# A change to a kernel

A Trainium2 kernel in raw Bass. Each change is traced through the code before it is run; then its result is given, and at the end why.

## The inputs

From the reference program:

~~~python
kernel_name = 'mk_audio_tower_d1_tok_audfeat1024_r4_b59509'
~~~

The reference program's inputs, by name, type and shape:

~~~text
x: float32 [64, 1, 750]
L0_tok_w1: float32 [32, 1, 15]
L0_tok_b1: float32 [32]
L0_tok_w2: float32 [64, 32, 7]
L0_tok_b2: float32 [64]
L0_tok_w3: float32 [256, 64, 9]
L0_tok_b3: float32 [256]
L0_tok_w4: float32 [256, 8, 3]
L0_tok_b4: float32 [256]
L0_tok_w5: float32 [256, 256, 1]
L0_tok_b5: float32 [256]
L0_tok_rope_freqs: float32 [8]
L0_tok_norm_w: float32 [256]
L0_attn_w_qkv: float32 [256, 3072]
L0_attn_w_out: float32 [1024, 256]
L0_attn_b_out: float32 [256]
L0_attn_ln_gamma: float32 [256]
L0_attn_ln_beta: float32 [256]
L0_ffn_Wg: float32 [256, 8]
L0_ffn_W1: float32 [8, 256, 512]
L0_ffn_W2: float32 [8, 512, 256]
~~~

## The kernel

This version passes the check below. Parts that the changes do not touch are left out, as marked.

~~~python
from contextlib import ExitStack
import concourse.bass as bass
from concourse import mybir
F32 = mybir.dt.float32
F32R = mybir.dt.float32r
BF16 = mybir.dt.bfloat16
ALU = mybir.AluOpType
ACT = mybir.ActivationFunctionType
AX = mybir.AxisListType
P = 128
CLIPS = 64
FRAMES = 5
DIM = 256
KC = DIM // P
HEADS, HEAD_DIM = 32, 32
INNER = HEADS * HEAD_DIM
HC = INNER // P
EXPERTS, HIDDEN = 8, 512
HK = HIDDEN // P
Q4 = 4
GROUP_CLIPS = 6
GT = GROUP_CLIPS * FRAMES
GROUPS = -(-CLIPS // GROUP_CLIPS)
STACKS = -(-GROUPS // Q4)
SLOTS = STACKS * P
TOK = GROUPS * GT
FULL_GROUPS = CLIPS // GROUP_CLIPS
REST_CLIPS = CLIPS - FULL_GROUPS * GROUP_CLIPS
C1, K1, S1, PAD1 = 32, 15, 8, 7
PER = 4
WINDOW = S1 * (PER - 1) + K1
L1 = 94
BLOCKS = 24
# ... lines 34 to 36 left out
PAIRS = (K3 + 1) // 2
H2_COLS = PAD3 + L2 + 1
BANK = 512
C1_STEP = BANK // CLIPS
C_PARTS = BLOCKS // C1_STEP
PAIR_COUNT = HC // 2
UNITS = STACKS * PAIR_COUNT
DEPTH = 3
SCOLS = 2 * GT
PROJ_BANK = 4
SHARED_PV = 3
OUT_BANK = (7, 7, 0)
TURN_BANK = (3, 2, 7)
UP_BANK = (1, 2, 3, 0)
WARM = (5, 3, 10, 3, 0, 3)
RAW_SLOTS, SPLIT_SLOTS = 4, 3
ECOLS = KC * HIDDEN + HK * DIM
PIECES = 4
PIECE = ECOLS // PIECES
SCALE = float(HEAD_DIM) ** -0.5
PI = 3.14159265358979
TWO_PI_HI, TWO_PI_MID, TWO_PI_LO = 6.28125, 1.9353071693331003e-03, 1.025271e-11
ROUNDER = 12582912.0
LN_EPS, RMS_EPS, ATT_EPS, TOP_EPS = 1e-5, 1e-8, 1e-6, 1e-8
COL_B1, COL_B2, COL_B3, COL_B4, COL_FRAME, COL_FREQ, COL_PHASE, COL_SIGN, SMALL = 0, 1, 2, 4, 6, 7, 39, 71, 103
ROW_NORM, ROW_BOUT, ROW_GAMMA, ROW_BETA, ROW_B5, ROWS = range(6)
def unit_of(u):
    s, p = divmod(u, PAIR_COUNT)
    return s, p, min(Q4, GROUPS - Q4 * s)
def build(nc, xw, small, w2, w3, w45, rows, consts, w_qkv, w_out, W1, W2, out):
    with ExitStack() as ctx:
        def sb(name, shape, dt=F32, life=ctx):
            return life.enter_context(nc.sbuf_tensor(name, shape, dt))
        def sem(name):
            return ctx.enter_context(nc.semaphore(name))
# ... lines 72 to 80 left out
        raw = sb("raw", [P, RAW_SLOTS, ECOLS])
# ... lines 82 to 91 left out
        exp_hi = sb("exp_hi", [P, SPLIT_SLOTS, ECOLS], F32R)
        exp_lo = sb("exp_lo", [P, SPLIT_SLOTS, ECOLS], F32R)
# ... lines 94 to 99 left out
        relu = sb("relu", [P, 2, TOK])
# ... lines 101 to 127 left out
        xT_hi = sb("xT_hi", [P, KC, SLOTS], F32R)
        xT_lo = sb("xT_lo", [P, KC, SLOTS], F32R)
# ... lines 130 to 145 left out
        ps = ctx.enter_context(nc.psum_tensor("ps", [P, 8, BANK], F32))
# ... lines 147 to 167 left out
        raw_low_pool = sem("raw_low_pool")
# ... lines 169 to 171 left out
        s_sum, s_inv, s_norm, s_turn = sem("s_sum"), sem("s_inv"), sem("s_norm"), sem("s_turn")
        pv_mm, att_high, att_low, att_zero = sem("pv_mm"), sem("att_high"), sem("att_low"), sem("att_zero")
        out_mm, out_bias = sem("out_mm"), sem("out_bias")
        ln_scaled, hb_ready = sem("ln_scaled"), sem("hb_ready")
        raw_high, raw_low = sem("raw_high"), sem("raw_low")
        gate_mm, g_step, g_exp, comb_ready = sem("gate_mm"), sem("g_step"), sem("g_exp"), sem("comb_ready")
        up_mm, relu_done, sq_done = sem("up_mm"), sem("relu_done"), sem("sq_done")
        hid_high, hid_low = sem("hid_high"), sem("hid_low")
        down_mm, mixed = sem("down_mm"), sem("mixed")
        stored = sem("stored")
        def v(s, *halves):
            return ("project", [("v", s, half) for half in halves])
        def qk(p, first=0, end=4):
            return ("project", [(kind, hc) for hc in (2 * p, 2 * p + 1) for kind in "qk"][first:end])
        plan = [v(0, 0), ("turn 1", 1), v(0, 1), ("turn 1", 2), qk(0),
                ("scores", 0), qk(1),
                ("scores", 1), qk(2),
                ("scores", 2), qk(3, 0, 2), ("pv", 0), qk(3, 2, 4),
                ("scores", 3), v(1, 0), ("pv", 1), v(1, 1),
# ... lines 191 to 199 left out
        items = [it for what, some in plan if what == "project" for it in some]
        item_at = {it: i for i, it in enumerate(items)}
        def done_before(kind, step):
            return sum(what == kind for what, _ in plan[:plan.index(step)])
        piece_order = [4, 5, 0, 2, 1, 3]
        DVE_LOW = 4
        def piece_of(it):
            if it[0] == "v":
                return 4 + it[2]
            return (0 if it[0] == "q" else 2) + it[1] // 4
        split_after = {u: [] for u in range(UNITS)}
        for n in range(PIECES * (1 + SPLIT_SLOTS)):
            split_after[n if n < PIECES else PIECES + 1 + (n - PIECES) * 7 // 12].append(divmod(n, PIECES))
        POOL_SPLITS = 3
        def low_split(j, pieces):
            if j == POOL_SPLITS:
                return raw_low_pool, pieces
            return raw_low, PIECES * (j if j < POOL_SPLITS else j - 1) + pieces
        def steps_of(u):
            at = plan.index(("scores", u))
            end = plan.index(("scores", u + 1)) if u + 1 < UNITS else len(plan)
            return plan[at + 1:end]
        def moving(x, kc, first=0, end=GROUPS):
            return x[:, kc, :].rearrange("p (g t) -> p g t", t=32)[:, first:end, 0:GT]
        def down_at(e, s):
            if e == EXPERTS - 1:
                return ps[:, (6, 7, 0)[s], 0:DIM]
            return ps[:, 4 + 2 * (e % 2) + s // 2, DIM * (s % 2):DIM * (s % 2) + DIM]
        def pads(x):
            g = x.rearrange("p n (g t) -> p n g t", t=32)
            return g[:, :, 0:GROUPS, GT:], g[:, :, GROUPS, :]
        def product(pe, dst, pairs):
            for i, ((w_hi, w_lo), (x_hi, x_lo)) in enumerate(pairs):
                pe.matmul(dst, w_hi, x_hi, start=(i == 0), stop=False)
                pe.matmul(dst, w_hi, x_lo, start=False, stop=False)
                last = pe.matmul(dst, w_lo, x_hi, start=False, stop=(i == len(pairs) - 1))
            return last
        def att_copy(dst, u):
            s, p, quads = unit_of(u)
            base = 0 if u < SHARED_PV else PROJ_BANK
            d = dst[:, 2 * p:2 * p + 2, P * s:P * (s + 1)].rearrange("p c (q i) -> p q c i", q=Q4)
            a = ps[:, base:base + Q4, 0:SCOLS].rearrange("p q (c t) -> p q c t", t=GT)
            return d[:, 0:quads, :, 0:GT], a[:, 0:quads]
        block = ctx.enter_context(nc.Block())
        @block.sync
        def _(sp):
            for c in range(C_PARTS):
                a = slice(P + BANK * c if c else 0, P + BANK * (c + 1))
                sp.dma_start(xw_s[:, a], xw[:, a]).then_inc(ld_x[c], 16)
                if c == 0:
                    sp.dma_start(small_s[:], small).then_inc(ld_small, 16)
            sp.dma_start(w2_s[:], w2).then_inc(ld_w2, 16)
            sp.dma_start(w3_s[:], w3).then_inc(ld_w3, 16)
            qkv_v = w_qkv.rearrange("(k p) n -> p k n", p=P)
            def load_qkv(some):
                for i in some:
                    a = slice(BANK * i, BANK * (i + 1))
                    sp.dma_start(qkv_raw[:, :, a], qkv_v[:, :, a]).then_inc(ld_qkv[i], 16)
            load_qkv(piece_order[0:2])
            sp.dma_start(w45_s[:], w45).then_inc(ld_w45, 16)
            sp.dma_start(rows_s[:].rearrange("p a b -> p (a b)"), rows.broadcast_to([P, ROWS * DIM])).then_inc(ld_rows, 16)
            load_qkv(piece_order[2:6])
            sp.dma_start(consts_s[:], consts).then_inc(ld_consts, 16)
            sp.wait_ge(conv5_mm, STACKS)
            for j in range(EXPERTS + 1):
                slot = j % RAW_SLOTS
                if j >= RAW_SLOTS:
                    sp.wait_ge(raw_high, PIECES * (j - RAW_SLOTS + 1))
                    sp.wait_ge(*low_split(j - RAW_SLOTS, PIECES))
                if j == 0:
                    sp.dma_start(raw[:, slot, :].rearrange("p (k d) -> p k d", k=HC),
                                 w_out.rearrange("(k p) d -> p k d", p=P)).then_inc(ld_raw[slot], 32)
                    continue
                e = j - 1
                sp.dma_start(raw[:, slot, 0:KC * HIDDEN].rearrange("p (k n) -> p k n", k=KC),
                             W1[e].rearrange("(k p) n -> p k n", p=P)).then_inc(ld_raw[slot], 16)
                sp.dma_start(raw[:, slot, KC * HIDDEN:].rearrange("p (k n) -> p k n", k=HK),
                             W2[e].rearrange("(k p) n -> p k n", p=P)).then_inc(ld_raw[slot], 16)
            out_rows = out.rearrange("b t d -> (b t) d")
            for g in range(GROUPS):
                s, q = divmod(g, Q4)
                sp.wait_ge(mixed, STACKS * (EXPERTS - 1) + s + 1)
                n = min(GT, CLIPS * FRAMES - GT * g)
                sp.dma_start(out_rows[GT * g:GT * g + n, :], h[32 * q:32 * q + n, s, :]).then_inc(stored, 16)
            sp.wait_ge(stored, 16 * GROUPS)
        @block.tensor
        def _(pe):
            def keep_warm(n, bank, columns=BANK):
                for _ in range(n):
                    pe.matmul(ps[:, bank, 0:columns], zeros[:, 0:P], zeros[:, 0:columns], start=True, stop=True)
            pe.wait_ge(zeros_ready, 1)
            keep_warm(WARM[0], 7)
            for c in range(C_PARTS):
                pe.wait_ge(ld_x[c], 16)
# ... lines 294 to 298 left out
            for c in range(C_PARTS):
                pe.wait_ge(conv1_act, c + 1)
                for b in range(2):
                    at = (C1_STEP * c + b) * CLIPS
                    mm = pe.matmul(ps[0:C2, 3 + c, :], w2_s[:, b, :], h1[:, at:at + BANK], start=(b == 0), stop=(b == 1))
                mm.then_inc(conv2_mm, 1)
            keep_warm(WARM[1], 7)
            pe.wait_ge(ld_w3, 16)
# ... lines 307 to 309 left out
            for m in range(KC):
                for j in range(PAIRS):
                    k = P if 2 * j + 1 < K3 else C2
                    x = h2[0:k, 2 * j:2 * j + S3 * (FRAMES - 1) + 1:S3, :]
                    mm = pe.matmul(ps[:, 6 + m, 0:FRAMES * CLIPS], w3_s[0:k, j, P * m:P * (m + 1)], x,
                                   start=(j == 0), stop=(j == PAIRS - 1))
                mm.then_inc(conv3_mm, 1)
            pe.wait_ge(ld_w45, 16)
            for m in range(KC):
                pe.wait_ge(conv3_act, m + 1)
                for j in range(3):
                    mm = pe.matmul(ps[:, m, 0:FRAMES * CLIPS], w4_s[:, m, j, :], h3[:, m, j:j + FRAMES, :],
                                   start=(j == 0), stop=(j == 2))
                mm.then_inc(conv4_mm, 1)
            pe.wait_ge(const_ready, 1)
            pe.wait_ge(ld_rows, 16)
# ... lines 326 to 328 left out
            for s in range(STACKS):
                for k in range(KC):
                    mm = pe.matmul(ps[:, 2 + s, 0:DIM], h4[:, k, P * s:P * (s + 1)], w5_s[:, k, :],
                                   start=False, stop=(k == KC - 1))
                mm.then_inc(conv5_mm, 1)
            def turn(n, s, bank):
                pe.wait_ge(xn_ready, STACKS * n + s + 1)
                for k in range(KC):
                    mm = pe.transpose(ps[:, bank, P * k:P * (k + 1)], xn[:, s, P * k:P * (k + 1)], ident_s)
                mm.then_inc(xT_mm, 1)
            def split_ready(n):
                pe.wait_ge(xT_high, n)
                pe.wait_ge(xT_low, n)
            def project(some):
                for it in some:
                    i = item_at[it]
                    piece = piece_order.index(piece_of(it)) + 1
                    pe.wait_ge(qkv_high, piece)
                    if piece <= DVE_LOW:
                        pe.wait_ge(qkv_low, piece)
                    else:
                        pe.wait_ge(qkv_low_pool, piece - DVE_LOW)
# ... lines 351 to 388 left out
            def pv(u):
                s, p, quads = unit_of(u)
                pe.wait_ge(s_turn, u + 1)
                if p == 0:
                    pe.wait_ge(proj_out, item_at[("v", s, 1)] + 1)
                if quads == Q4 and done_before("out", ("pv", u)):
                    pe.wait_ge(out_bias, done_before("out", ("pv", u)))
                if u < SHARED_PV:
                    pe.wait_ge(s_shift, done_before("scores", ("pv", u)))
                elif u == SHARED_PV:
                    pe.wait_ge(proj_out, len(items))
                else:
                    pe.wait_ge(att_high, u)
                    pe.wait_ge(att_low, u)
                base = 0 if u < SHARED_PV else PROJ_BANK
                for hcl in range(2):
                    for b in range(Q4):
                        head = 4 * (2 * p + hcl) + b
                        for q in range(quads):
                            mm = pe.matmul(ps[32 * b:32 * b + 32, base + q, GT * hcl:GT * (hcl + 1)],
                                           v_s[32 * q:32 * q + GT, s, 32 * head:32 * head + 32],
                                           probT[32 * q:32 * q + GT, u % DEPTH, 2 * b + hcl, 0:GT],
                                           start=True, stop=True)
                mm.then_inc(pv_mm, 1)
            def out_project(s):
                pe.wait_ge(att_high, PAIR_COUNT * (s + 1))
                pe.wait_ge(att_low, PAIR_COUNT * (s + 1))
                if s == 0:
                    pe.wait_ge(raw_high, PIECES)
                    pe.wait_ge(raw_low, PIECES)
                if s < STACKS - 1:
                    with_quad_3 = min(done_before("pv", ("out", s)), (GROUPS // Q4) * PAIR_COUNT)
                    pe.wait_ge(att_high, with_quad_3)
                    pe.wait_ge(att_low, with_quad_3)
                else:
                    pe.wait_ge(s_shift, UNITS)
                a = slice(P * s, P * (s + 1))
                product(pe, ps[:, OUT_BANK[s], 0:DIM],
                        [((att_hi[:, hc, a], att_lo[:, hc, a]), (wout_hi[:, hc, :], wout_lo[:, hc, :]))
                         for hc in range(HC)]).then_inc(out_mm, 1)
            pe.wait_ge(ld_consts, 16)
            keep_warm(WARM[2], 7)
# ... lines 431 to 433 left out
            for what, arg in plan:
# ... lines 435 to 447 left out
                    pv(arg)
                elif what == "turn 2":
                    if arg == 0:
                        pe.wait_ge(s_shift, UNITS)
                    turn(1, arg, TURN_BANK[arg])
                elif what == "out":
                    out_project(arg)
            def up(e, first=0, end=GROUPS):
                pe.wait_ge(raw_high, PIECES * (e + 1) + PIECES // 2)
                pe.wait_ge(*low_split(e + 1, PIECES // 2))
                slot = e % SPLIT_SLOTS
                for m in range(HK):
                    n = HK * e + m
                    if n >= 4 and first == 0:
                        pe.wait_ge(relu_done, n - 3)
                    if n == 3:
                        pe.wait_ge(out_bias, STACKS)
                    pairs = []
                    for k in range(KC):
                        at = k * HIDDEN + P * m
                        pairs.append(((exp_hi[:, slot, at:at + P], exp_lo[:, slot, at:at + P]),
                                      (moving(xT_hi, k, first, end), moving(xT_lo, k, first, end))))
                    mm = product(pe, ps[:, UP_BANK[n % 4], GT * first:GT * end], pairs)
                    if end == GROUPS:
                        mm.then_inc(up_mm, 1)
            def gate(s):
                a = slice(P * s, P * (s + 1))
                product(pe, ps[:, 6, EXPERTS * s:EXPERTS * (s + 1)],
                        [((xT_hi[:, k, a], xT_lo[:, k, a]), (gate_hi[:, k, :], gate_lo[:, k, :]))
                         for k in range(KC)]).then_inc(gate_mm, 1)
            def down(e):
                pe.wait_ge(hid_high, HK * (e + 1))
                pe.wait_ge(hid_low, HK * (e + 1))
                if e >= 2:
                    pe.wait_ge(mixed, STACKS * (e - 1))
                pe.wait_ge(raw_high, PIECES * (e + 2))
                pe.wait_ge(*low_split(e + 1, PIECES))
                slot = e % SPLIT_SLOTS
                for s in range(STACKS):
                    pairs = []
                    for k in range(HK):
                        at = KC * HIDDEN + k * DIM
                        n = HK * (e % 2) + k
                        pairs.append(((hid_hi[:, n, P * s:P * (s + 1)], hid_lo[:, n, P * s:P * (s + 1)]),
                                      (exp_hi[:, slot, at:at + DIM], exp_lo[:, slot, at:at + DIM])))
                    product(pe, down_at(e, s), pairs).then_inc(down_mm, 1)
            split_ready(STACKS + 2)
            up(0, 0, 2 * Q4)
# ... lines 496 to 512 left out
        def _(act):
            b1 = small_s[:, COL_B1:COL_B1 + 1]
            act.wait_ge(ld_small, 16)
            for c in range(C_PARTS):
                act.wait_ge(conv1_mm, c + 1)
                at, n = (C1_STEP * c + 1) * CLIPS, BANK
                if c == C_PARTS - 1:
                    n = BANK - CLIPS
                    act.activation(h1[0:64, at + n:at + BANK], ps[0:64, c, n:BANK], ACT.Gelu, bias=b1[0:64, :])
                act.activation(h1[:, at:at + n], ps[:, c, 0:n], ACT.Gelu, bias=b1).then_inc(conv1_act, 1)
            act.wait_ge(pad_zero, 2)
            for c in range(C_PARTS):
# ... lines 525 to 535 left out
            for m in range(KC):
# ... lines 537 to 543 left out
                act.activation(dst[:, FULL_GROUPS, 0:REST_CLIPS * FRAMES].rearrange("p (b t) -> p b t", t=FRAMES),
                               src[:, full:CLIPS, :], ACT.Gelu, bias=bias).then_inc(conv4_act, 1)
            for s in range(STACKS):
                act.wait_ge(conv5_mm, s + 1)
                act.activation(x5[:, s, :], ps[:, 2 + s, 0:DIM], ACT.Gelu).then_inc(conv5_act, 1)
            for s in range(STACKS):
                act.wait_ge(rope_y, s + 1)
                act.activation(xn[:, s, :], ropa[:, s, :], ACT.Square, accum_out=ssq[:, s:s + 1]).then_inc(squares, 1)
            def turned(n, s, bank):
                act.wait_ge(xT_mm, STACKS * n + s + 1)
                src = ps[:, bank, 0:KC * P].rearrange("p (k i) -> p k i", k=KC)
                act.activation(xT_hi[:, :, P * s:P * (s + 1)], src, ACT.Copy).then_inc(xT_high, 1)
            def copy_out(some):
                for it in some:
                    i = item_at[it]
                    act.wait_ge(proj_mm, i + 1)
                    bank = PROJ_BANK + i % 4
                    if it[0] == "v":
                        dst, src = v_s[:, it[1], BANK * it[2]:BANK * (it[2] + 1)], ps[:, bank, :]
                    else:
                        dst, src = (qT if it[0] == "q" else kT)[:, it[1], :], ps[:, bank, 0:TOK]
                    act.activation(dst, src, ACT.Copy).then_inc(proj_out, 1)
            def exponentials(u):
                act.wait_ge(s_shift, u + 1)
                e = prob[:, u % DEPTH, :, 0:GT]
                act.activation(e, e, ACT.Exp, scale=SCALE).then_inc(s_exp, 1)
            def attended(u):
                act.wait_ge(pv_mm, u + 1)
                if u == 0:
                    act.wait_ge(att_zero, 1)
                dst, src = att_copy(att_hi, u)
                act.activation(dst, src, ACT.Copy).then_inc(att_high, 1)
            def split(j, piece):
                act.wait_ge(ld_raw[j % RAW_SLOTS], 32 * (j // RAW_SLOTS + 1))
                if j >= 1:
                    if j <= SPLIT_SLOTS:
                        act.wait_ge(proj_mm, len(items))
                    else:
                        act.wait_ge(down_mm, STACKS * (j - SPLIT_SLOTS))
                a = slice(PIECE * piece, PIECE * (piece + 1))
                dst = wout_hi[:].rearrange("p k d -> p (k d)") if j == 0 else exp_hi[:, (j - 1) % SPLIT_SLOTS, :]
                act.activation(dst[:, a], raw[:, j % RAW_SLOTS, a], ACT.Copy).then_inc(raw_high, 1)
            def follow(steps):
                for what, arg in steps:
                    if what == "project":
                        copy_out(arg)
                    elif what == "turn 1":
                        turned(0, arg, arg)
                    elif what == "pv":
                        attended(arg)
                    elif what == "turn 2":
                        turned(1, arg, TURN_BANK[arg])
# ... lines 596 to 601 left out
                    split(j, piece)
            turned(1, 2, TURN_BANK[2])
            for e in range(EXPERTS):
                for m in range(HK):
                    n = HK * e + m
                    act.wait_ge(up_mm, n + 1)
                    if n >= 2:
                        act.wait_ge(sq_done, n - 1)
                        act.wait_ge(hid_high, n - 1)
                    act.activation(relu[:, n % 2, :], ps[:, UP_BANK[n % 4], 0:TOK], ACT.Relu).then_inc(relu_done, 1)
                    act.wait_ge(relu_done, n + 1)
                    if e >= 2:
                        act.wait_ge(down_mm, STACKS * (e - 1))
                    if n == 0:
                        act.wait_ge(pad_zero, 5)
                    dst = hid_hi[:, n % (2 * HK), :].rearrange("p (g t) -> p g t", t=32)[:, 0:GROUPS, 0:GT]
                    act.activation(dst, relu[:, n % 2, :].rearrange("p (g t) -> p g t", t=GT), ACT.Square)\
                       .then_inc(hid_high, 1)
                if e == 0:
# ... lines 621 to 626 left out
        def _(pool):
            pool.memset(h1[:, 0:CLIPS], 0.0).then_inc(pad_zero, 1)
            pool.memset(h2[:, 0:PAD3, :], 0.0)
            pool.memset(h2[:, PAD3 + L2 - 1:, :], 0.0).then_inc(pad_zero, 1)
            pool.memset(h3[:, :, 0:FRAMES + 2:FRAMES + 1, :], 0.0).then_inc(pad_zero, 1)
            pool.memset(h4[:], 0.0).then_inc(pad_zero, 1)
            pool.memset(ones_s[:], 1.0).then_inc(const_ready, 1)
# ... lines 634 to 642 left out
            n_root = [0]
            def inverse_root(kind, s, src, scale, eps):
                pool.tensor_scalar(var[:, kind, s:s + 1], src, scale, eps, ALU.mult, ALU.add).then_inc(rstd_var, 1)
                n_root[0] += 1
                pool.wait_ge(rstd_var, n_root[0])
                pool.tensor_tensor(rstd[:, kind, s:s + 1], var[:, kind, s:s + 1], power[:, 0:1], ALU.pow)\
                    .then_inc(root[kind], 1)
            def rms_root(s):
                pool.wait_ge(squares, s + 1)
                inverse_root(0, s, ssq[:, s:s + 1], 1.0 / DIM, RMS_EPS)
            def ln_root(kind, s):
                pool.wait_ge(mv_ready[kind], s + 1)
                inverse_root(kind, s, mv[:, kind - 1, s, 1:2], 1.0, ATT_EPS if kind == 2 else LN_EPS)
            rms_root(0)
            ln_root(1, 0)
            rms_root(1)
            ln_root(1, 1)
            rms_root(2)
            ln_root(1, 2)
            pool.wait_ge(ld_consts, 16)
            pool.tensor_copy(maskq_s[:], maskq_f)
            pool.tensor_copy(maskk_s[:], maskk_f).then_inc(const_ready, 1)
            pool.wait_ge(qkv_low, DVE_LOW)
            pool.wait_ge(qkv_low_pool, len(piece_order) - DVE_LOW)
            for x in (att_hi, att_lo):
                for pad in pads(x[:].bitcast(F32)):
                    ms = pool.memset(pad, 0.0)
            ms.then_inc(att_zero, 1)
            for s in range(STACKS):
                pool.tensor_tensor(hb[:, s, :], h[:, s, :], rows_s[:, ROW_BETA, :], ALU.add).then_inc(hb_ready, 1)
            def normed(u):
                pool.wait_ge(s_inv, u + 1)
                e = prob[:, u % DEPTH, :, 0:GT]
                pool.tensor_tensor(e, e, ssum[:, u % DEPTH, :, None].broadcast_to([P, Q4 * 2, GT]), ALU.mult)\
                    .then_inc(s_norm, 1)
            def split(piece):
                a = slice(PIECE * piece, PIECE * (piece + 1))
                slot = (POOL_SPLITS - 1) % SPLIT_SLOTS
                pool.wait_ge(raw_high, PIECES * POOL_SPLITS + piece + 1)
                pool.tensor_tensor(exp_lo[:, slot, a], raw[:, POOL_SPLITS % RAW_SLOTS, a],
                                   exp_hi[:, slot, a].bitcast(F32), ALU.subtract).then_inc(raw_low_pool, 1)
            for u in range(UNITS):
                if u:
                    normed(u - 1)
                for what, arg in steps_of(u):
                    if what == "out" and arg < STACKS - 1:
                        ln_root(2, arg)
                    elif what == "residual":
                        ln_root(3, arg)
                    elif what == "finish":
                        normed(arg)
                for j, piece in split_after[u]:
                    if j == POOL_SPLITS and u < UNITS - 1:
                        split(piece)
            pool.wait_ge(pv_mm, UNITS)
            for x in (hid_hi, hid_lo):
                for pad in pads(x[:].bitcast(F32)):
                    ms = pool.memset(pad, 0.0)
            ms.then_inc(pad_zero, 1)
            for j, piece in split_after[UNITS - 1]:
                if j == POOL_SPLITS:
                    split(piece)
            ln_root(2, 2)
            ln_root(3, 2)
            for n in range(HK * EXPERTS):
                pool.wait_ge(relu_done, n + 1)
                if n >= 2:
                    pool.wait_ge(hid_low, n - 1)
                pool.tensor_tensor(sq[:, n % 2, :], relu[:, n % 2, :], relu[:, n % 2, :], ALU.mult).then_inc(sq_done, 1)
        @block.vector
        def _(dve):
            dve.memset(zeros[:], 0.0).then_inc(zeros_ready, 1)
            dve.memset(h1[64:P, BLOCKS * CLIPS:], 0.0).then_inc(end_zero, 1)
            dve.wait_ge(ld_small, 16)
            phase = small_s[:, COL_PHASE:COL_PHASE + 32]
            n_angle = [0]
            def angle_step(ins):
                n_angle[0] += 1
                ins.then_inc(angle, 1)
                dve.wait_ge(angle, n_angle[0])
# ... lines 723 to 732 left out
            def round_qkv(n):
                a = slice(BANK * piece_order[n], BANK * (piece_order[n] + 1))
                dve.wait_ge(ld_qkv[piece_order[n]], 16)
                dve.tensor_copy(qkv_hi[:, :, a], qkv_raw[:, :, a]).then_inc(qkv_high, 1)
            def rest_qkv(n):
                a = slice(BANK * piece_order[n], BANK * (piece_order[n] + 1))
                dve.wait_ge(qkv_high, n + 1)
                dve.tensor_tensor(qkv_lo[:, :, a], qkv_raw[:, :, a], qkv_hi[:, :, a].bitcast(F32), ALU.subtract)\
                   .then_inc(qkv_low, 1)
            def up_half(c):
                dve.wait_ge(conv2_act, c + 1)
                at = PAD3 + C1_STEP * c
                dve.tensor_copy(h2[C2:P, at - 1:at - 1 + C1_STEP, :], h2[0:C2, at:at + C1_STEP, :]).then_inc(conv2_up, 1)
            dve.wait_ge(pad_zero, 2)
            round_qkv(0)
# ... lines 748 to 762 left out
            def rope_products(s):
                dve.wait_ge(conv5_act, s + 1)
                x, a, b = (t[:, s, :].rearrange("p (h d) -> p h d", d=16) for t in (x5, ropa, ropb))
                dve.tensor_tensor(a, x, cos_b, ALU.mult).then_inc(rope_part, 1)
                for i in range(2):
                    dve.tensor_tensor(b[:, :, i::2], x[:, :, 1 - i::2], sin_b[:, :, i::2], ALU.mult).then_inc(rope_part, 1)
            def rope_sum(s):
                dve.wait_ge(rope_part, 3 * (s + 1))
                dve.tensor_tensor(ropa[:, s, :], ropa[:, s, :], ropb[:, s, :], ALU.add).then_inc(rope_y, 1)
            def rms(s):
                dve.wait_ge(rope_y, s + 1)
                dve.wait_ge(root[0], s + 1)
                dve.scalar_tensor_tensor(out=h[:, s, :], in0=ropa[:, s, :], scalar=rstd[:, 0, s:s + 1],
                                         in1=rows_s[:, ROW_NORM, :], op0=ALU.mult, op1=ALU.mult).then_inc(h_ready, 1)
            def moments(kind, s, src, ready, count):
                dve.wait_ge(ready, count)
                dve.bn_stats(stats[:, s, :], src[:, s, :]).then_inc(stat_ready[kind], 1)
                dve.wait_ge(stat_ready[kind], s + 1)
                dve.bn_aggr(mv[:, kind - 1, s, :], stats[:, s, :]).then_inc(mv_ready[kind], 1)
            def normalize(kind, s):
                dve.wait_ge(root[kind], s + 1)
                dve.wait_ge(mv_ready[kind], s + 1)
                dve.tensor_scalar(xn[:, s, :], h[:, s, :], mv[:, kind - 1, s, 0:1], rstd[:, kind, s:s + 1],
                                  ALU.subtract, ALU.mult).then_inc(xn_ready, 1)
            def turned(n, s, bank):
                dve.wait_ge(xT_high, STACKS * n + s + 1)
                a = slice(P * s, P * (s + 1))
                src = ps[:, bank, 0:KC * P].rearrange("p (k i) -> p k i", k=KC)
                dve.tensor_tensor(xT_lo[:, :, a], src, xT_hi[:, :, a].bitcast(F32), ALU.subtract).then_inc(xT_low, 1)
            dve.wait_ge(ld_rows, 16)
            for s in (0, 1):
                rope_products(s)
                rope_sum(s)
            rms(0)
            moments(1, 0, h, h_ready, 1)
            rope_products(2)
            rope_sum(2)
            rms(1)
            normalize(1, 0)
            moments(1, 1, h, h_ready, 2)
            rms(2)
            turned(0, 0, 0)
            moments(1, 2, h, h_ready, 3)
            normalize(1, 1)
            normalize(1, 2)
            turned(0, 1, 1)
            turned(0, 2, 2)
            dve.tensor_copy(gate_hi[:], gate_s).then_inc(gate_split, 1)
            dve.wait_ge(gate_split, 1)
            dve.tensor_tensor(gate_lo[:], gate_s, gate_hi[:].bitcast(F32), ALU.subtract).then_inc(gate_split, 1)
            def top(u):
                dve.wait_ge(score_mm, u + 1)
                src = ps[:, 0:Q4, 0:SCOLS].rearrange("p b (c t) -> p b c t", t=GT)
                dve.tensor_reduce(smax[:, u % DEPTH].rearrange("p (b c) -> p b c", b=Q4), src, AX.X, ALU.max).then_inc(s_max, 1)
            def shift(u):
                dve.wait_ge(s_max, u + 1)
                if u == 0:
                    dve.wait_ge(prob_zero, 1)
                if u >= DEPTH:
                    dve.wait_ge(s_turn, u - DEPTH + 1)
                src = ps[:, 0:Q4, 0:SCOLS].rearrange("p b (c t) -> p b c t", t=GT)
                m = smax[:, u % DEPTH].rearrange("p (b c) -> p b c", b=Q4)
                dst = prob[:, u % DEPTH].rearrange("p (b c) t -> p b c t", b=Q4)[:, :, :, 0:GT]
                dve.tensor_tensor(dst, src, m[:, :, :, None].broadcast_to([P, Q4, 2, GT]), ALU.subtract).then_inc(s_shift, 1)
            def sums(u):
                dve.wait_ge(s_exp, u + 1)
                dve.tensor_reduce(ssum[:, u % DEPTH], prob[:, u % DEPTH, :, 0:GT], AX.X, ALU.add).then_inc(s_sum, 1)
            def inverse(u):
                dve.wait_ge(s_sum, u + 1)
                dve.reciprocal(ssum[:, u % DEPTH], ssum[:, u % DEPTH]).then_inc(s_inv, 1)
            def turn_probs(u):
                dve.wait_ge(s_norm, u + 1)
                if u >= DEPTH:
                    dve.wait_ge(pv_mm, u - DEPTH + 1)
                dve.transpose(probT[:, u % DEPTH].rearrange("p c t -> p (c t)"),
                              prob[:, u % DEPTH].rearrange("p c t -> p (c t)")).then_inc(s_turn, 1)
            def attended(u):
                dve.wait_ge(att_high, u + 1)
                (dst, src), (hi, _) = att_copy(att_lo, u), att_copy(att_hi, u)
                dve.tensor_tensor(dst, src, hi.bitcast(F32), ALU.subtract).then_inc(att_low, 1)
            def split(j, piece):
                dve.wait_ge(raw_high, PIECES * j + piece + 1)
                a = slice(PIECE * piece, PIECE * (piece + 1))
                if j == 0:
                    dst, hi = wout_lo[:].rearrange("p k d -> p (k d)"), wout_hi[:].rearrange("p k d -> p (k d)")
                else:
                    dst, hi = exp_lo[:, (j - 1) % SPLIT_SLOTS, :], exp_hi[:, (j - 1) % SPLIT_SLOTS, :]
                dve.tensor_tensor(dst[:, a], raw[:, j % RAW_SLOTS, a], hi[:, a].bitcast(F32), ALU.subtract)\
                   .then_inc(raw_low, 1)
            def biased(s):
                dve.wait_ge(out_mm, s + 1)
                dve.tensor_tensor(x5[:, s, :], ps[:, OUT_BANK[s], 0:DIM], rows_s[:, ROW_BOUT, :], ALU.add)\
                   .then_inc(out_bias, 1)
                moments(2, s, x5, out_bias, s + 1)
            def residual(s):
                dve.wait_ge(mv_ready[2], s + 1)
                dve.scalar_tensor_tensor(out=ropa[:, s, :], in0=x5[:, s, :], scalar=mv[:, 1, s, 0:1],
                                         in1=rows_s[:, ROW_GAMMA, :], op0=ALU.subtract, op1=ALU.mult).then_inc(ln_scaled, 1)
                dve.wait_ge(ln_scaled, s + 1)
                dve.wait_ge(root[2], s + 1)
                dve.wait_ge(hb_ready, s + 1)
                dve.scalar_tensor_tensor(out=h[:, s, :], in0=ropa[:, s, :], scalar=rstd[:, 2, s:s + 1],
                                         in1=hb[:, s, :], op0=ALU.mult, op1=ALU.add).then_inc(h_ready, 1)
                moments(3, s, h, h_ready, STACKS + s + 1)
            for u in range(UNITS):
                top(u)
                if u >= 1:
                    sums(u - 1)
                shift(u)
                if u >= 1:
                    inverse(u - 1)
                if u >= 1:
                    turn_probs(u - 1)
                for what, arg in steps_of(u):
                    if what == "pv":
                        attended(arg)
                    elif what == "out" and arg < STACKS - 1:
                        biased(arg)
                    elif what == "residual":
                        residual(arg)
                    elif what == "normalize":
                        normalize(3, arg)
                    elif what == "turn 2":
                        turned(1, arg, TURN_BANK[arg])
                    elif what == "finish":
                        sums(arg)
                        inverse(arg)
                        turn_probs(arg)
                for j, piece in split_after[u]:
                    if j != POOL_SPLITS:
                        split(j, piece)
            biased(2)
            residual(2)
            normalize(3, 2)
            turned(1, 2, TURN_BANK[2])
            def gate():
                n_gate = [0]
                def step(ins):
                    n_gate[0] += 1
                    ins.then_inc(g_step, 1)
                    dve.wait_ge(g_step, n_gate[0])
                def wide(x):
                    return x[:, :, None].broadcast_to([P, STACKS, EXPERTS])
                dve.wait_ge(gate_mm, STACKS)
                step(dve.tensor_copy(logit[:].rearrange("p s e -> p (s e)"), ps[:, 6, 0:STACKS * EXPERTS]))
                step(dve.tensor_reduce(gmax[:], logit[:], AX.X, ALU.max))
                step(dve.tensor_tensor(logit[:], logit[:], wide(gmax), ALU.subtract))
                dve.wait_ge(g_exp, 1)
                step(dve.tensor_reduce(gsum[:], logit[:], AX.X, ALU.add))
                step(dve.reciprocal(gsum[:], gsum[:]))
                probs = gprob[:, :, 0:EXPERTS]
                step(dve.tensor_tensor(probs, logit[:], wide(gsum), ALU.mult))
                for s in range(STACKS):
                    step(dve.max(gtop[:, s, :], gprob[:, s, 0:EXPERTS]))
                step(dve.tensor_copy(gfind[:, :, 0:2], gtop[:, :, 0:2]))
                for s in range(STACKS):
                    step(dve.match_replace(gleft[:, s, :], gfind[:, s, :], gprob[:, s, :], -2.0))
                step(dve.tensor_tensor(comb[:], gleft[:, :, 0:EXPERTS], probs, ALU.not_equal))
                step(dve.tensor_tensor(comb[:], comb[:], probs, ALU.mult))
                step(dve.tensor_tensor(gsum[:], gtop[:, :, 0], gtop[:, :, 1], ALU.add))
                step(dve.tensor_scalar(gsum[:], gsum[:], TOP_EPS, None, ALU.add))
                step(dve.reciprocal(gsum[:], gsum[:]))
                dve.tensor_tensor(comb[:], comb[:], wide(gsum), ALU.mult).then_inc(comb_ready, 1)
            def low_parts(e):
                for m in range(HK):
                    n = HK * e + m
                    dve.wait_ge(sq_done, n + 1)
                    dve.wait_ge(hid_high, n + 1)
                    if n == 0:
                        dve.wait_ge(pad_zero, 5)
                    hi, lo = (x[:, n % (2 * HK), :].rearrange("p (g t) -> p g t", t=32)[:, 0:GROUPS, 0:GT]
                              for x in (hid_hi, hid_lo))
                    dve.tensor_tensor(lo, sq[:, n % 2, :].rearrange("p (g t) -> p g t", t=GT), hi.bitcast(F32),
                                      ALU.subtract).then_inc(hid_low, 1)
            def mix(e):
                for s in range(STACKS):
                    dve.wait_ge(down_mm, STACKS * e + (s if e == EXPERTS - 1 else max(s, 1)) + 1)
                    if e:
                        dve.wait_ge(mixed, STACKS * (e - 1) + s + 1)
                    dve.scalar_tensor_tensor(out=h[:, s, :], in0=down_at(e, s), scalar=comb[:, s, e:e + 1], in1=h[:, s, :],
                                             op0=ALU.mult, op1=ALU.add).then_inc(mixed, 1)
            low_parts(0)
            gate()
# ... lines 946 to 953 left out
_OUT = ((CLIPS, FRAMES, DIM), "float32")
def kernel(**inputs):
# ... lines 956 to 969 left out
    slot = np.arange(P)
# ... lines 971 to 973 left out
    small[:, COL_SIGN:COL_SIGN + 32] = np.concatenate([np.ones(16, f), np.tile(np.array([-1.0, 1.0], f), 8)])
# ... lines 975 to 979 left out
    small[:, COL_B1] = np.tile(a["L0_tok_b1"], PER)
# ... lines 981 to 983 left out
    small[:, COL_FREQ:COL_FREQ + 32] = np.tile(np.repeat(a["L0_tok_rope_freqs"], 2), 2)
# ... lines 985 to 987 left out
        at = PER - PAD2 + j
# ... lines 989 to 996 left out
        first = o % P // per_group * per_group
# ... lines 998 to 1010 left out
    for name, value in arrays.items():
        sent[f"in_{name}"] = np.ascontiguousarray(value)
        args.append(nc.dram_tensor(f"in_{name}", value.shape, mybir.dt.from_np(value.dtype), kind="ExternalInput").ap())
    out = nc.dram_tensor("out_tokens", _OUT[0], mybir.dt.from_np(np.dtype(_OUT[1])), kind="ExternalOutput").ap()
# ... lines 1015 to 1017 left out
~~~

## The check

Each version is built for the chip and then run in the instruction-level simulator with its race detector on. The run must end, and the outputs must be finite and agree with the reference within bounds. A version can fail by a data race, a semaphore race, a deadlock, NaN or inf, wrong values, a read of memory that it has not written, or a refusal by the build. The simulator fills memory that was never written with NaN and refuses most reads of bytes that still belong to an earlier tile. The race detector takes semaphore waits and drains, with what follows from them, as order. Queue order serves between TensorE's matmuls and transposes, except in the row-tile case below; on another engine it does not order a compute instruction's write after an earlier compute instruction's read, whatever the distance. It also counts as data races, when nothing orders them, two engines on one PSUM bank and 32-partition quadrant, reads included; two matmuls from different row tiles of one tiling mode into one bank and quadrant; and two Pool instructions in which different Q7 cores both read or both write the same 16 partitions, the cores being counted from each operand's start partition. A wait on an engine's compute instruction covers its earlier compute instructions. Most reads of SBUF or PSUM bytes last written under another tensor's name are refused, padding included.

## Change 1, to the kernel above

~~~diff
--- before.py
+++ after.py
@@ -48,7 +48,8 @@
 OUT_BANK = (7, 7, 0)
 TURN_BANK = (3, 2, 7)
 UP_BANK = (1, 2, 3, 0)
-WARM = (5, 3, 10, 3, 0, 3)
+WARM = (5, 3, 24, 12, 4, 4)
+POOL_STORES = (1,)
 RAW_SLOTS, SPLIT_SLOTS = 4, 3
 ECOLS = KC * HIDDEN + HK * DIM
 PIECES = 4
@@ -178,7 +179,7 @@
         up_mm, relu_done, sq_done = sem("up_mm"), sem("relu_done"), sem("sq_done")
         hid_high, hid_low = sem("hid_high"), sem("hid_low")
         down_mm, mixed = sem("down_mm"), sem("mixed")
-        stored = sem("stored")
+        stored, stored_pool = sem("stored"), sem("stored_pool")
         def v(s, *halves):
             return ("project", [("v", s, half) for half in halves])
         def qk(p, first=0, end=4):
@@ -209,12 +210,12 @@
             return (0 if it[0] == "q" else 2) + it[1] // 4
         split_after = {u: [] for u in range(UNITS)}
         for n in range(PIECES * (1 + SPLIT_SLOTS)):
-            split_after[n if n < PIECES else PIECES + 1 + (n - PIECES) * 7 // 12].append(divmod(n, PIECES))
-        POOL_SPLITS = 3
-        def low_split(j, pieces):
-            if j == POOL_SPLITS:
-                return raw_low_pool, pieces
-            return raw_low, PIECES * (j if j < POOL_SPLITS else j - 1) + pieces
+            split_after[n if n < PIECES else PIECES + 1 + (n - PIECES) // 2].append(divmod(n, PIECES))
+        def for_pool(j, piece):
+            return 1 <= j <= SPLIT_SLOTS and piece % 2 == 1
+        def low_count(j, pieces, of_pool):
+            order = [divmod(n, PIECES) for n in range(PIECES * j + pieces)]
+            return sum(for_pool(*it) == of_pool for it in order)
         def steps_of(u):
             at = plan.index(("scores", u))
             end = plan.index(("scores", u + 1)) if u + 1 < UNITS else len(plan)
@@ -240,6 +241,7 @@
             d = dst[:, 2 * p:2 * p + 2, P * s:P * (s + 1)].rearrange("p c (q i) -> p q c i", q=Q4)
             a = ps[:, base:base + Q4, 0:SCOLS].rearrange("p q (c t) -> p q c t", t=GT)
             return d[:, 0:quads, :, 0:GT], a[:, 0:quads]
+        out_rows = out.rearrange("b t d -> (b t) d")
         block = ctx.enter_context(nc.Block())
         @block.sync
         def _(sp):
@@ -265,7 +267,9 @@
                 slot = j % RAW_SLOTS
                 if j >= RAW_SLOTS:
                     sp.wait_ge(raw_high, PIECES * (j - RAW_SLOTS + 1))
-                    sp.wait_ge(*low_split(j - RAW_SLOTS, PIECES))
+                    sp.wait_ge(raw_low, low_count(j - RAW_SLOTS, PIECES, False))
+                    if j > RAW_SLOTS:
+                        sp.wait_ge(raw_low_pool, low_count(j - RAW_SLOTS, PIECES, True))
                 if j == 0:
                     sp.dma_start(raw[:, slot, :].rearrange("p (k d) -> p k d", k=HC),
                                  w_out.rearrange("(k p) d -> p k d", p=P)).then_inc(ld_raw[slot], 32)
@@ -275,13 +279,16 @@
                              W1[e].rearrange("(k p) n -> p k n", p=P)).then_inc(ld_raw[slot], 16)
                 sp.dma_start(raw[:, slot, KC * HIDDEN:].rearrange("p (k n) -> p k n", k=HK),
                              W2[e].rearrange("(k p) n -> p k n", p=P)).then_inc(ld_raw[slot], 16)
-            out_rows = out.rearrange("b t d -> (b t) d")
             for g in range(GROUPS):
                 s, q = divmod(g, Q4)
+                if q in POOL_STORES:
+                    continue
                 sp.wait_ge(mixed, STACKS * (EXPERTS - 1) + s + 1)
                 n = min(GT, CLIPS * FRAMES - GT * g)
                 sp.dma_start(out_rows[GT * g:GT * g + n, :], h[32 * q:32 * q + n, s, :]).then_inc(stored, 16)
-            sp.wait_ge(stored, 16 * GROUPS)
+            by_pool = sum(g % Q4 in POOL_STORES for g in range(GROUPS))
+            sp.wait_ge(stored, 16 * (GROUPS - by_pool))
+            sp.wait_ge(stored_pool, 16 * by_pool)
         @block.tensor
         def _(pe):
             def keep_warm(n, bank, columns=BANK):
@@ -454,8 +461,10 @@
                     out_project(arg)
             def up(e, first=0, end=GROUPS):
                 pe.wait_ge(raw_high, PIECES * (e + 1) + PIECES // 2)
-                pe.wait_ge(*low_split(e + 1, PIECES // 2))
+                pe.wait_ge(raw_low, low_count(e + 1, PIECES // 2, False))
+                pe.wait_ge(raw_low_pool, low_count(e + 1, PIECES // 2, True))
                 slot = e % SPLIT_SLOTS
+                last = first > 0
                 for m in range(HK):
                     n = HK * e + m
                     if n >= 4 and first == 0:
@@ -465,9 +474,9 @@
                     pairs = []
                     for k in range(KC):
                         at = k * HIDDEN + P * m
-                        pairs.append(((exp_hi[:, slot, at:at + P], exp_lo[:, slot, at:at + P]),
-                                      (moving(xT_hi, k, first, end), moving(xT_lo, k, first, end))))
-                    mm = product(pe, ps[:, UP_BANK[n % 4], GT * first:GT * end], pairs)
+                        x = [t[:, k, 32 * first:] if last else moving(t, k, first, end) for t in (xT_hi, xT_lo)]
+                        pairs.append(((exp_hi[:, slot, at:at + P], exp_lo[:, slot, at:at + P]), x))
+                    mm = product(pe, ps[:, UP_BANK[n % 4], GT * first:GT * first + P if last else GT * end], pairs)
                     if end == GROUPS:
                         mm.then_inc(up_mm, 1)
             def gate(s):
@@ -481,7 +490,8 @@
                 if e >= 2:
                     pe.wait_ge(mixed, STACKS * (e - 1))
                 pe.wait_ge(raw_high, PIECES * (e + 2))
-                pe.wait_ge(*low_split(e + 1, PIECES))
+                pe.wait_ge(raw_low, low_count(e + 1, PIECES, False))
+                pe.wait_ge(raw_low_pool, low_count(e + 1, PIECES, True))
                 slot = e % SPLIT_SLOTS
                 for s in range(STACKS):
                     pairs = []
@@ -608,7 +618,12 @@
                     if n >= 2:
                         act.wait_ge(sq_done, n - 1)
                         act.wait_ge(hid_high, n - 1)
-                    act.activation(relu[:, n % 2, :], ps[:, UP_BANK[n % 4], 0:TOK], ACT.Relu).then_inc(relu_done, 1)
+                    ahead = TOK if e else 2 * Q4 * GT
+                    if e == 0:
+                        act.activation(relu[:, n % 2, ahead:].rearrange("p (g t) -> p g t", t=GT),
+                                       ps[:, UP_BANK[n % 4], ahead:ahead + P].rearrange("p (g t) -> p g t", t=32)
+                                       [:, 0:GROUPS - 2 * Q4, 0:GT], ACT.Relu)
+                    act.activation(relu[:, n % 2, 0:ahead], ps[:, UP_BANK[n % 4], 0:ahead], ACT.Relu).then_inc(relu_done, 1)
                     act.wait_ge(relu_done, n + 1)
                     if e >= 2:
                         act.wait_ge(down_mm, STACKS * (e - 1))
@@ -654,10 +669,10 @@
                 pool.wait_ge(mv_ready[kind], s + 1)
                 inverse_root(kind, s, mv[:, kind - 1, s, 1:2], 1.0, ATT_EPS if kind == 2 else LN_EPS)
             rms_root(0)
+            rms_root(1)
             ln_root(1, 0)
-            rms_root(1)
+            rms_root(2)
             ln_root(1, 1)
-            rms_root(2)
             ln_root(1, 2)
             pool.wait_ge(ld_consts, 16)
             pool.tensor_copy(maskq_s[:], maskq_f)
@@ -675,15 +690,18 @@
                 e = prob[:, u % DEPTH, :, 0:GT]
                 pool.tensor_tensor(e, e, ssum[:, u % DEPTH, :, None].broadcast_to([P, Q4 * 2, GT]), ALU.mult)\
                     .then_inc(s_norm, 1)
-            def split(piece):
+            def split(j, piece):
                 a = slice(PIECE * piece, PIECE * (piece + 1))
-                slot = (POOL_SPLITS - 1) % SPLIT_SLOTS
-                pool.wait_ge(raw_high, PIECES * POOL_SPLITS + piece + 1)
-                pool.tensor_tensor(exp_lo[:, slot, a], raw[:, POOL_SPLITS % RAW_SLOTS, a],
-                                   exp_hi[:, slot, a].bitcast(F32), ALU.subtract).then_inc(raw_low_pool, 1)
+                slot = (j - 1) % SPLIT_SLOTS
+                pool.wait_ge(raw_high, PIECES * j + piece + 1)
+                pool.tensor_tensor(exp_lo[:, slot, a], raw[:, j % RAW_SLOTS, a], exp_hi[:, slot, a].bitcast(F32),
+                                   ALU.subtract).then_inc(raw_low_pool, 1)
             for u in range(UNITS):
                 if u:
                     normed(u - 1)
+                    for j, piece in split_after[u - 1]:
+                        if for_pool(j, piece):
+                            split(j, piece)
                 for what, arg in steps_of(u):
                     if what == "out" and arg < STACKS - 1:
                         ln_root(2, arg)
@@ -691,17 +709,11 @@
                         ln_root(3, arg)
                     elif what == "finish":
                         normed(arg)
-                for j, piece in split_after[u]:
-                    if j == POOL_SPLITS and u < UNITS - 1:
-                        split(piece)
             pool.wait_ge(pv_mm, UNITS)
             for x in (hid_hi, hid_lo):
                 for pad in pads(x[:].bitcast(F32)):
                     ms = pool.memset(pad, 0.0)
             ms.then_inc(pad_zero, 1)
-            for j, piece in split_after[UNITS - 1]:
-                if j == POOL_SPLITS:
-                    split(piece)
             ln_root(2, 2)
             ln_root(3, 2)
             for n in range(HK * EXPERTS):
@@ -709,6 +721,12 @@
                 if n >= 2:
                     pool.wait_ge(hid_low, n - 1)
                 pool.tensor_tensor(sq[:, n % 2, :], relu[:, n % 2, :], relu[:, n % 2, :], ALU.mult).then_inc(sq_done, 1)
+            for g in range(GROUPS):
+                s, q = divmod(g, Q4)
+                if q in POOL_STORES:
+                    pool.wait_ge(mixed, STACKS * (EXPERTS - 1) + s + 1)
+                    n = min(GT, CLIPS * FRAMES - GT * g)
+                    pool.dma_start(out_rows[GT * g:GT * g + n, :], h[32 * q:32 * q + n, s, :]).then_inc(stored_pool, 16)
         @block.vector
         def _(dve):
             dve.memset(zeros[:], 0.0).then_inc(zeros_ready, 1)
@@ -795,17 +813,17 @@
                 rope_sum(s)
             rms(0)
             moments(1, 0, h, h_ready, 1)
+            rms(1)
             rope_products(2)
+            normalize(1, 0)
             rope_sum(2)
-            rms(1)
-            normalize(1, 0)
             moments(1, 1, h, h_ready, 2)
+            turned(0, 0, 0)
+            normalize(1, 1)
             rms(2)
-            turned(0, 0, 0)
             moments(1, 2, h, h_ready, 3)
-            normalize(1, 1)
+            turned(0, 1, 1)
             normalize(1, 2)
-            turned(0, 1, 1)
             turned(0, 2, 2)
             dve.tensor_copy(gate_hi[:], gate_s).then_inc(gate_split, 1)
             dve.wait_ge(gate_split, 1)
@@ -871,7 +889,9 @@
                 shift(u)
                 if u >= 1:
                     inverse(u - 1)
-                if u >= 1:
+                    for j, piece in split_after[u - 1]:
+                        if not for_pool(j, piece):
+                            split(j, piece)
                     turn_probs(u - 1)
                 for what, arg in steps_of(u):
                     if what == "pv":
@@ -888,9 +908,6 @@
                         sums(arg)
                         inverse(arg)
                         turn_probs(arg)
-                for j, piece in split_after[u]:
-                    if j != POOL_SPLITS:
-                        split(j, piece)
             biased(2)
             residual(2)
             normalize(3, 2)
~~~

### Trace

1. Hunks in order.
   - `WARM` counts change at indices 2 to 5, and `POOL_STORES` is new.
   - The semaphore `stored_pool` is new.
   - `split_after` is remapped; `for_pool` and `low_count` replace `low_split`.
   - `out_rows` is hoisted; SP's `raw` reuse waits and its store loop change.
   - PE `up` and `down` wait on both low counters. The tail of `up` takes 128 columns of `xT_*` into columns 240:368 of its bank.
   - ACT reads the e = 0 ReLU in two parts.
   - Pool reorders its roots, takes odd pieces of j = 1..3, and issues three stores.
   - DVE reorders its prologue and moves its splits before `turn_probs`.

2. Constants: GROUPS = 11, STACKS = 3, UNITS = 12, SLOTS = 384, ECOLS = 1024 + 1024 = 2048, PIECE = 512. The new map sends n = 0..3 to units 0..3, n = 4,5 to unit 5, and n = 14,15 to `4 + 1 + 10//2..11//2` = 10. Pool and DVE now consume `split_after[u - 1]` at u, so `split_after[11]` would never run. It is empty, so no piece is dropped.

3. Do the counts match the increments? DVE does j = 0 whole (4) and pieces 0, 2 of j = 1..3, reaching 10. Pool does pieces 1, 3, reaching 6. `up(0)` needs `low_count(1, 2, False)` = 5 and True = 1, which are exactly j = 1 pieces 0 and 1, columns 0:1024 (W1). `down(0)` needs 6 and 2. `up(3)` needs j = 4: 4 + 6 + 2 = 12 on `raw_low`, and Pool 6. `for_pool` is false for j = 4..8, so these belong to DVE; their DVE calls are in lines left out. Each counter has one incrementing engine, issuing in the same order that `low_count` counts.

4. SP reuse of `raw`: j = 4 waits `raw_low` 4, with no Pool part because j = 0 has none. j = 5 waits 6 and 2, j = 7 waits 10 and 6, and j = 8 waits 12 and 6. Both readers of each slot have finished before the load.

5. Who orders Pool's writes to `exp_lo` slots 0 and 1 against earlier users? `pool.wait_ge(raw_high, PIECES * j + piece + 1)` follows ACT's `act.wait_ge(proj_mm, len(items))`, which follows PE's projections; ACT also waited for `ld_raw`. On slot reuse at j = 4, DVE waits `raw_high`, ACT waited `down_mm` 3, and `down(0)` waited `raw_low_pool` 2. The chain from Pool's write to DVE's overwrite is complete.

6. Could the moved splits deadlock? At u, DVE waits for ACT's splits of u - 1. ACT reaches them after `steps_of(u - 1)`, whose visible `pv` is u - 3 (for instance `("pv", 1)` follows scores 3). That needs `turn_probs(u - 3)`, already done at DVE's iteration u - 2. Step `turn_probs(u - 1)` comes after the split, but ACT's u - 1 work does not need it. Pool runs `normed(u - 1)` first, needing `inverse(u - 1)`, which DVE issues before its split; Pool's split then waits for ACT alone. For j = 1, all projections must finish before ACT's unit 5 ends; the old DVE waited for this even earlier, before `top(6)`. The remaining plan lines are left out, but no new cycle appears.

7. Prologue order. DVE `rms(1)` needs `root[0]` 2: Pool's second call is now `rms_root(1)`, needing `squares` 2, from `rope_sum(1)`, already issued. `normalize(1, 0)` needs `root[1]` 1, Pool's third call, fed by `moments(1, 0)`. `rope_sum(2)` then frees `squares` 3 and Pool's `rms_root(2)`; `ln_root(1, 1)` follows and serves `normalize(1, 1)`. `turned(0, 0, 0)` needs ACT's turn, which follows all three squares, so `rope_sum(2)` must precede it, and does. `turned(0, 1, 1)` needs `xn_ready` 2, issued before. PE's intervening `v(0, 0)` uses stack 0, whose low part was issued; the detailed waits of `project` are partly left out.

8. Does the reorder lose an ordering on `xn`? ACT's Square writes `xn[:, s]`, and `normalize(1, s)` overwrites it. `root[1]` at s + 1 comes after Pool's `squares` wait for that s, since each `rms_root(s)` still precedes `ln_root(1, s)`. `rstd_var` counts follow call order through `n_root`. `h`, `stats` and `mv` use separate s slices.

9. Tail of `up(0)`. `t[:, k, 32 * first:]` with first = 8 is columns 256:384, 128 wide. The destination is `GT * first:GT * first + P` = 240:368, within one 2 KiB bank. The slice conditional binds only to the stop. Are columns 286:288 or 352:384 unwritten? `turned` writes all 128 columns of stack 2 at once, from all 128 partitions of `xn`; the gate already reads them. `h4[:]` is zeroed and the `att` pads are zeroed, so pad rows are produced too. The tail's `start` clears the bank's bits, but the group on 0:240 has already stopped, and the PSUM page of the Trainium skill says data stays.

10. ACT for e = 0: columns 240:368 as four groups of 32, then `0:3, 0:30`, into `relu` 240:330 as three groups of 30. Shapes agree, and group g lands at 240 + 30(g - 8). The second ACTIVATE covers 0:240 and carries `relu_done`; a wait on it covers the earlier one. Both writes come after `sq_done` and `hid_high` waits. The `up_mm` increment comes after the tail. PE's reuse at n = 4 waits `relu_done` 1, so both PSUM reads are finished. For e = 1, ahead = 330 and `last` is false, so the layouts match again.

11. Stores: q = 1 gives g = 1, 5, 9 on Pool, and SP has 8. SP waits `stored` 128 and `stored_pool` 48, both full totals, consistent with the DMA page's rule that only the full count means all data landed. Pool waits `mixed` 22, 23, 24, the final DVE write per stack. n is 30 for each; g = 10 stays with SP with 20 rows. A plain SBUF to DRAM copy is legal from GpSimd, and DRAM rows are disjoint. `out_rows` is defined before both blocks.

12. Removing Pool's late splits leaves the `hid` pad memsets behind `pv_mm` 12 as before; nothing else waited on their position. `ln_root(2, 2)` follows directly. New Pool splits start at partition 0, so cores keep their own partitions.

13. Warm-up: `keep_warm(WARM[2], 7)` runs 24 zero products in bank 7 where 10 ran before, by TensorE alone. Index 4 rises from 0 to 4, and its call and bank are in lines left out; a bank clash there cannot be excluded or shown. Indices 3 and 5 only lengthen existing runs.

14. No printed line gives a fault. The riskiest new access is Pool's odd-piece write into `exp_lo`; it closes with `pe.wait_ge(raw_low_pool, low_count(e + 1, PIECES, True))` on the reader side and the `raw_high` wait on the writer side. The remaining doubt is the bank used with `WARM[4]`, where a data race would be the failure. The forecast is a pass.

Verdict before the run: it passes the check (chance of passing: 81 in 100).

### Result

The version passed the check.

## Why change 1 passed

A near version deadlocked:

~~~text
DeadlockException: Deadlock detected!
simulate(): machine quiescent with 5 timeline(s) still parked — deadlock:
  Core 0: SP is stuck at I-92 (DMACopy, kernel.py:314): raw_low_pool (Sem158) is 5 and must be >= 6. Everything found on this core that adds to it has run; PL I-2544 (TensorTensor, kernel.py:731) is the last in program order.
  Core 0: PE is stuck at I-1579 (EventSemaphore, just before kernel.py:270): raw_low_pool (Sem158) is 5 and must be >= 6. Everything found on this core that adds to it has run; PL I-2544 (TensorTensor, kernel.py:731) is the last in program order.
[cut]
~~~

From that version to this one (the hunks that bear on the fault; 3 others are left out):

~~~diff
--- before.py
+++ after.py
@@ -217,40 +217,4 @@
             order = [divmod(n, PIECES) for n in range(PIECES * j + pieces)]
             return sum(for_pool(*it) == of_pool for it in order)
-        def v(s, *halves):
-            return ("project", [("v", s, half) for half in halves])
-        def qk(p, first=0, end=4):
-            return ("project", [(kind, hc) for hc in (2 * p, 2 * p + 1) for kind in "qk"][first:end])
-        plan = [v(0, 0), ("turn 1", 1), v(0, 1), ("turn 1", 2), qk(0),
-                ("scores", 0), qk(1),
-                ("scores", 1), qk(2),
-                ("scores", 2), qk(3, 0, 2), ("pv", 0), qk(3, 2, 4),
-                ("scores", 3), v(1, 0), ("pv", 1), v(1, 1),
-                ("scores", 4), v(2, 0), ("pv", 2), v(2, 1),
-                ("scores", 5), ("pv", 3),
-                ("scores", 6), ("pv", 4),
-                ("scores", 7), ("out", 0),
-                ("scores", 8), ("residual", 0), ("pv", 5),
-                ("scores", 9), ("normalize", 0), ("pv", 6),
-                ("scores", 10), ("pv", 7),
-                ("scores", 11), ("pv", 8), ("finish", 11), ("out", 1), ("pv", 9), ("residual", 1), ("turn 2", 0),
-                ("pv", 10), ("normalize", 1), ("pv", 11), ("turn 2", 1), ("out", 2)]
-        items = [it for what, some in plan if what == "project" for it in some]
-        item_at = {it: i for i, it in enumerate(items)}
-        def done_before(kind, step):
-            return sum(what == kind for what, _ in plan[:plan.index(step)])
-        piece_order = [4, 5, 0, 2, 1, 3]
-        DVE_LOW = 4
-        def piece_of(it):
-            if it[0] == "v":
-                return 4 + it[2]
-            return (0 if it[0] == "q" else 2) + it[1] // 4
-        split_after = {u: [] for u in range(UNITS)}
-        for n in range(PIECES * (1 + SPLIT_SLOTS)):
-            split_after[n if n < PIECES else PIECES + 1 + (n - PIECES) * 7 // 12].append(divmod(n, PIECES))
-        POOL_SPLITS = 3
-        def low_split(j, pieces):
-            if j == POOL_SPLITS:
-                return raw_low_pool, pieces
-            return raw_low, PIECES * (j if j < POOL_SPLITS else j - 1) + pieces
         def steps_of(u):
             at = plan.index(("scores", u))
~~~

The easiest place to break was draining the split list. Pool and DVE now run `split_after[u - 1]` at iteration u, so `split_after[11]` is never visited. The line that keeps this safe is `PIECES + 1 + (n - PIECES) // 2`: n = 15 goes to 5 + 11 // 2 = 10, and list 11 stays empty.

In the near version a second plan block stood after `low_count` and rebuilt `split_after` with `* 7 // 12`. There n = 15 goes to 5 + 77 // 12 = 11. That entry is `divmod(15, 4)` = (3, 3), an odd piece of j = 3, which `for_pool` gives to Pool. Pool therefore makes 5 of its 6 increments, while `low_count(3, PIECES, True)` demands 6. The message says the same: `raw_low_pool` "is 5 and must be >= 6", and all that adds to it has run. SP's wait is likely that for j = 7. PE's is likely in `down(2)` or `up(3)`, the first calls that ask for 6; their order is in lines left out.

The rule comes from code and message: a wait count must not exceed the increments the loops issue. The kernel before the change could keep `* 7 // 12`, because it drained `split_after[u]` in the same iteration and ended with `split_after[UNITS - 1]`.

On a chip. No chip run of this version is shown, and a pass in the simulator leaves that open.

The trace in hindsight. The forecast was right. Step 2 decided it: it saw that `split_after[11]` would never run and showed it empty; step 3 matched the totals 10 and 6.

Step 4 is false in "j = 8 waits 12 and 6". `low_count(4, PIECES, False)` counts 20 pieces less 6 of Pool's, so the wait is 14 and 6. The value 12 belongs to `up(3)`, which needs only half of j = 4. The conclusion on slot reuse still holds.

Steps 3, 6, 7 and 13 rested partly on left-out lines: later DVE splits, the plan's tail, `project`, and the bank used with `WARM[4]`. The pass settles these for the simulator, including step 13's doubt about a bank race.

To carry over. When a loop is changed to consume a schedule list one iteration late, compute which entry the last index holds and compare the increments really issued with every wait count derived from the full list.
